# A change to a kernel

A Trainium2 kernel in raw Bass. Each change is traced through the code before it is run; then its result is given, and at the end why.

## The inputs

The reference program's inputs, by name, type and shape:

~~~text
L0_attn_hidden_states: float32 [4, 512, 256]
L0_attn_in_proj_w: float32 [1344, 256]
L0_attn_conv_w: float32 [768, 4]
L0_attn_conv_b: float32 [768]
L0_attn_dt_bias: float32 [64]
L0_attn_A_log: float32 [64]
L0_attn_D: float32 [64]
L0_attn_norm_w: float32 [512]
L0_attn_out_proj_w: float32 [256, 512]
L0_ffn_w_gate_up: float32 [2048, 256]
L0_ffn_w_proj: float32 [256, 1024]
~~~

## The kernel

This version passes the check below. Parts that the changes do not touch are left out, as marked.

~~~python
from contextlib import ExitStack
import numpy as np
import concourse.bass as bass
from concourse import mybir
F32 = mybir.dt.float32
F16 = mybir.dt.float16
BF16 = mybir.dt.bfloat16
ALU = mybir.AluOpType
ACT = mybir.ActivationFunctionType
P = 128
BATCH, SEQ, DM = 4, 512, 256
TPB = SEQ // P
TILES = BATCH * TPB
DIN, HEADS, STATE, TAPS = 512, 64, 128, 4
HD = DIN // HEADS
CONV = DIN + 2 * STATE
NCH = CONV // P
CB, CC = NCH - 2, NCH - 1
PROJ = DIN + CONV + HEADS
KT = DM // P
HID = 4 * DM
HALVES = HID // 512
HT = HID // P
GROUP = 64
EPS = 1e-5
EPS32 = float(np.finfo(np.float32).eps)
SIZES = [64, 32, 16, 8, 4, 2, 1]
LV = len(SIZES)
NSEG = LV + 1
SEG_END, SEG_START = LV - 1, LV
E_ALL, E_ONE = NSEG, NSEG + 1
ROUNDS = (NSEG + 2) // 2
DECAYS = range(2), range(2, ROUNDS)
XS2 = 2.0 ** 11
HS2 = 2.0 ** 10
_e = np.linspace(0.0, 1.0, 20001)[1:]
_z = _e / (2.0 + _e)
LOG1P = [float(c) for c in np.polynomial.polynomial.Polynomial.fit(_z * _z, np.log1p(_e) / _z, 5).convert().coef]
NQ = KT * 2 * HALVES + HT // 2
QR = 4
ITEMS = [[("level", l) for l in range(LV)] + [("off", 0)] * (i > 0) + [("state", 0)] * (i < TPB - 1)
         for i in range(TPB)]
FLAT = [(i, kind, l) for i in range(TPB) for kind, l in ITEMS[i]]
POOL_PRE = {1, 4}
N_ITEMS = len(FLAT)
def is_pre(kind, l):
    return kind == "state" or (kind == "level" and l < LV - 1)
def on_pool(kind, l):
    return kind == "level" and l in POOL_PRE
FIRST_OF = [sum(len(x) for x in ITEMS[:i]) for i in range(TPB + 1)]
PRE_AT = [sum(is_pre(k, l) for _, k, l in FLAT[:n]) for n in range(N_ITEMS + 1)]
PREP_AT = [sum(is_pre(k, l) and on_pool(k, l) for _, k, l in FLAT[:n]) for n in range(N_ITEMS + 1)]
PREV_AT = [PRE_AT[n] - PREP_AT[n] for n in range(N_ITEMS + 1)]
POST_AT = [sum(k != "state" for _, k, _ in FLAT[:n]) for n in range(N_ITEMS + 1)]
ST_AT = [sum(k == "state" for _, k, _ in FLAT[:n]) for n in range(N_ITEMS + 1)]
ITEM_OF_PRE = [n for n in range(N_ITEMS) if is_pre(FLAT[n][1], FLAT[n][2])]
N_PREP, N_PREV, N_POST, N_ST = PREP_AT[-1], PREV_AT[-1], POST_AT[-1], ST_AT[-1]
XR, TR = 4, 5
TURN_H, DOWN = 1, 3
GATE_UP = 2
TURN_Y, MAMBA = 4, 5
CB_NEXT = 5
SIDE, SHARES = 4, 5
FRONT = {(0, 1): [("turn_x", 0)], (0, 2): [("dt", 0), ("gate", 0)], (0, 3): [("gate", 1)],
         (0, 4): [("gate", 2), ("gate", 3)],
         (1, 0): [("conv", 0)], (1, 1): [("conv", 1)], (1, 3): [("decays", 0)], (1, 4): [("decays", 1)],
         (2, 0): [("conv", 2)], (2, 1): [("conv", 3)], (2, 3): [("conv", 4)],
         (3, 0): [("conv", 5)], (3, 1): [("back_x", 0)], (3, 2): [("back_x", 1)], (3, 3): [("back_x", 2)],
         (3, 4): [("back_x", 3), ("back_b", 0)]}
START = [("turn_x", 0), ("dt", 0), ("gate", 0), ("gate", 1), ("weights", 0), ("gate", 2), ("gate", 3),
         ("weights", 1), ("conv", 0), ("weights", 2), ("conv", 1), ("weights", 3), ("conv", 2), ("weights", 4),
         ("conv", 3), ("weights", 5), ("conv", 4), ("weights", 6), ("conv", 5), ("weights", 7), ("back_x", 0),
         ("back_x", 1), ("weights", 8), ("back_x", 2), ("back_x", 3), ("weights", 9), ("back_b", 0), ("weights", 10),
         ("decays", 0), ("weights", 11), ("decays", 1)]
WEIGHTS_AHEAD = 2
assert [k for part, k in START if part == "weights"] == list(range(NQ))
DT_STEPS = 12
def user_before(n, ring, uses):
    if n >= ring:
        return 0, n - ring
    return 1, max(m for m in range(uses) if m % ring == n % ring)
def constants():
    k = np.arange(P)[:, None]
    r = np.arange(P)[None, :]
    seg, blk = [], []
    for s in SIZES[:-1]:
        even = (r // s) % 2 == 0
        same = k // s == r // s
        seg.append(np.where(even, same & (k > r), same & (k <= r)))
    seg += [k > r, k <= r]
    for s in SIZES:
        blk.append(((k // s) % 2 == 0) & (r // s == k // s + 1))
    return np.concatenate([k == r] + seg + [k == k + 0 * r] + blk, axis=1).astype(np.float32)
N_CONST = P * (1 + NSEG + 1 + LV)
def build(nc, x_in, wi_in, wo_in, wf_in, cw_in, cb_in, dtb_in, alog_in, d_in, nw_in, const_in, out):
    with ExitStack() as ctx:
        def sb(name, shape, dt=F32):
            return ctx.enter_context(nc.sbuf_tensor(name, shape, dt))
        def sem(name):
            return ctx.enter_context(nc.semaphore(name))
        bank = [ctx.enter_context(nc.psum_tensor(f"bank{i}", [P, 512], F32)) for i in range(8)]
        GB, UB = bank[0], bank[1]
        SCAN = [bank[2], bank[3]]
        TB = [bank[4], bank[5]]
        MB, OB = bank[6], bank[7]
        wi = sb("wi", [P, KT, PROJ])
        wo = sb("wo", [P, DIN // P, DM])
        wq = sb("wq", [P, NQ, 512], BF16)
        groups = sb("groups", [P, P], BF16)
        cst = sb("cst", [P, N_CONST])
        convw = sb("convw", [P, NCH, TAPS])
        convb = sb("convb", [P, NCH])
        normw = sb("normw", [P, DIN // P])
        dtb = sb("dtb", [P, HEADS])
        aneg = sb("aneg", [P, HEADS])
        dskip = sb("dskip", [P, HEADS])
        mhalf = sb("mhalf", [P, TPB])
        ident = cst[:, 0:P]
        def segm(k):
            return cst[:, P * (1 + k):P * (2 + k)]
        ones = cst[:, P * (1 + NSEG):P * (2 + NSEG)]
        blkm = cst[:, P * (2 + NSEG):N_CONST].rearrange("p (l t) -> p l t", t=P)
        xall = sb("xall", [P, TILES, DM])
        stats = sb("stats", [P, TPB, 6])
        meanvar = sb("meanvar", [P, TPB, 3])
        vareps = sb("vareps", [P, TPB])
        rstd = sb("rstd", [P, TPB])
        xn = sb("xn", [P, TPB, DM])
        xnT = sb("xnT", [P, KT, SEQ])
        xhi = sb("xhi", [P, KT, 2 * SEQ], F16)
        xlo = sb("xlo", [P, KT, 2 * SEQ], F16)
        sgate = sb("sgate", [P, 2 * TPB, DIN])
        ca = sb("ca", [P, 2, SEQ])
        cb = sb("cb", [P, 2, SEQ])
        xcT = sb("xcT", [P, NCH, SEQ])
        xnat = sb("xnat", [P, TPB, DIN])
        bnat = sb("bnat", [P, TPB, STATE])
        dtraw = sb("dtraw", [P, TPB, HEADS])
        dneg = sb("dneg", [P, TPB, HEADS])
        dexp = sb("dexp", [P, TPB, HEADS])
        dz = sb("dz", [P, TPB, HEADS])
        dw = sb("dw", [P, TPB, HEADS])
        dacc = sb("dacc", [P, TPB, HEADS])
        dt_all = sb("dt_all", [P, 2 * TPB, HEADS])
        da_all = sb("da_all", [P, TPB, HEADS])
        expo = sb("expo", [P, 2 * TPB, NSEG + 2, HEADS])
        gmask = sb("gmask", [P, 2, LV, P])
        gdiag = sb("gdiag", [P, 2])
        coef = sb("coef", [P, 2, HEADS])
        xdt = sb("xdt", [P, 2, DIN])
        src = sb("src", [P, XR, DIN])
        res = sb("res", [P, TR, DIN])
        yacc = sb("yacc", [P, 2, DIN])
        state = sb("state", [P, DIN])
        hg = sb("hg", [P, DIN])
        hgT = sb("hgT", [P, DIN])
        hgss = sb("hgss", [P, 1])
        hgv = sb("hgv", [P, 1])
        hgr = sb("hgr", [P, 2])
        tf = sb("tf", [P, 2, 512])
        gjunk = sb("gjunk", [P, P])
        hh = sb("hh", [P, 2, HID])
        h, hn = hh[:, 0, :], hh[:, 1, :]
        hss = sb("hss", [P, 1])
        hv = sb("hv", [P, 1])
        hr = sb("hr", [P, 1])
        hhiT = sb("hhiT", [P, HID], F16)
        hloT = sb("hloT", [P, HID], F16)
        wstage = hh[:].rearrange("p a (b c) -> p (a b) c", c=512)
        wabs, wscale, wpos, wneg = (
            buf[:].rearrange("p a c -> p (a c)")[:, 0:QR * 256].bitcast(BF16).rearrange("p (b c) -> p b c", c=512)
            for buf in (yacc, tf, src, res))
        dden = dneg
        fout = sb("fout", [P, 2, DM])
        names = """x0_in xr_in wi_in wo_in wf_in small_in ident_in const_in
            groups_set mhalf_set aexp aneg_set wo_scaled
            q_cast q_abs q_sum q_scale q_pos q_neg q_dir q_hat q_diff q_done
            ln_stats ln_step ln_vareps ln_rstd ln_xn
            xnT_ps xnT_sb xhi_sb xlo_sb
            dt_ps dt_raw dt_neg dt_exp dt_step
            gate_ps gate_silu
            conv_ps conv_a conv_b conv_c conv_d conv_e conv_out
            xnat_ps xnat_sb
            seg_ps seg_exp one_exp g_ps bnat_ps bnat_sb g_diag g_masked xdt_sb coef_sb y_init
            pre_v pre_p item_ps post y_add state_decay state_new
            gu_ps ffn_silu ffn_h h_sumsq h_var h_rstd h_norm
            hT_ps hhi_sb hlo_sb ffn_ps ffn_out
            hg_sb hg_sumsq hg_var hg_rstd hgT_ps hgT_sb mamba_ps mamba_out
            out_ready out_stored""".split()
        s = {n: sem(n) for n in names}
        def heads(ap):
            return ap.rearrange("p (h q) -> p h q", q=HD)
        def decay(t4, k):
            e = expo[:, t4, k, :] if isinstance(t4, int) else \
                expo[:, bass.ds(t4, 1), k, :].rearrange("p o h -> p (o h)")
            return spread(e)
        def at_expo(bb, k, n):
            e = expo[:, 0:TPB] if isinstance(bb, int) and bb % 2 == 0 else \
                expo[:, TPB:2 * TPB] if isinstance(bb, int) else expo[:, bass.ds((bb % 2) * TPB, TPB)]
            return e[:, :, k:k + n, :].rearrange("p i k h -> p k i h")
        def spread(ap):
            return ap.unsqueeze(2).to_broadcast([P, HEADS, HD])
        def at_tile(buf, t):
            return buf[:, t, :] if isinstance(t, int) else buf[:, bass.ds(t, 1), :].rearrange("p o n -> p (o n)")
        def at_tiles(buf, t, n):
            return buf[:, t:t + n, :] if isinstance(t, int) else buf[:, bass.ds(t, n), :]
        def tokens(buf, k, t, n):
            return buf[:, k, t:t + n] if isinstance(t, int) else buf[:, k, bass.ds(t, n)]
        block = ctx.enter_context(nc.Block())
        @block.sync
        def _(sp):
            def bcast(v):
                return v.rearrange("(o n) -> o n", o=1).to_broadcast([P, HEADS])
            xr = x_in.rearrange("(t p) d -> p t d", p=P)
            sp.dma_start(xall[:, 0:TPB, :], xr[:, 0:TPB, :]).then_inc(s["x0_in"], 16)
            sp.dma_start(ident, const_in[:, 0:P]).then_inc(s["ident_in"], 16)
            sp.dma_start(wi[:], wi_in.rearrange("(k p) n -> p k n", p=P)).then_inc(s["wi_in"], 16)
            sp.dma_start(dtb[:], bcast(dtb_in)).then_inc(s["small_in"], 16)
            sp.dma_start(aneg[:], bcast(alog_in)).then_inc(s["small_in"], 16)
            sp.dma_start(convw[:], cw_in.rearrange("(c p) k -> p c k", p=P)).then_inc(s["small_in"], 16)
            sp.dma_start(convb[:], cb_in).then_inc(s["small_in"], 16)
            sp.dma_start(normw[:], nw_in).then_inc(s["small_in"], 16)
            sp.dma_start(dskip[:], bcast(d_in)).then_inc(s["small_in"], 16)
            sp.dma_start(wstage, wf_in[:, 0:QR, :]).then_inc(s["wf_in"], 16)
            sp.dma_start(cst[:, P:N_CONST], const_in[:, P:N_CONST]).then_inc(s["const_in"], 16)
            for r in range(1, NQ // QR):
                sp.wait_ge(s["q_abs"], QR * r)
                sp.dma_start(wstage, wf_in[:, QR * r:QR * (r + 1), :]).then_inc(s["wf_in"], 16)
            sp.dma_start(wo[:], wo_in.rearrange("(k p) n -> p k n", p=P)).then_inc(s["wo_in"], 16)
            sp.dma_start(xall[:, TPB:TILES, :], xr[:, TPB:TILES, :]).then_inc(s["xr_in"], 16)
            with sp.Fori(0, TILES) as t:
                sp.wait_ge(s["out_ready"], t + 1)
                sp.dma_start(out[bass.ds(t * P, P), :], at_tile(xall, t)).then_inc(s["out_stored"], 16)
            sp.wait_ge(s["out_stored"], 16 * TILES)
        @block.tensor
        def _(pe):
            mm = nc.tensor.matmul
            def front_a(bb):
                pe.wait_ge(s["ln_xn"], bb * TPB + TPB)
                for k in range(KT):
                    for i in range(TPB):
                        last = nc.tensor.transpose(TB[k][:, P * i:P * (i + 1)], xn[:, i, P * k:P * (k + 1)], ident)
                    last.then_inc(s["xnT_ps"], 1)
            def front_dt(bb):
                pe.wait_ge(s["xnT_sb"], bb * KT + KT)
                for i in range(TPB):
                    for k in range(KT):
                        last = mm(MB[:, HEADS * i:HEADS * (i + 1)], xnT[:, k, P * i:P * (i + 1)],
                                  wi[:, k, DIN + CONV:PROJ], start=k == 0, stop=k == KT - 1)
                last.then_inc(s["dt_ps"], 1)
            def front_gate(bb, i):
                if i >= 2:
                    pe.wait_ge(s["gate_silu"], bb * TPB + i - 1)
                for k in range(KT):
                    last = mm(bank[i % 2][:], xnT[:, k, P * i:P * (i + 1)], wi[:, k, 0:DIN],
                              start=k == 0, stop=k == KT - 1)
                last.then_inc(s["gate_ps"], 1)
            def channels(bb, c):
                if 2 <= c < CB:
                    pe.wait_ge(s["conv_d"], bb * NCH + c - 1)
                for k in range(KT):
                    last = mm(bank[c % 2][:], wi[:, k, DIN + P * c:DIN + P * (c + 1)], xnT[:, k, :],
                              start=k == 0, stop=k == KT - 1)
                last.then_inc(s["conv_ps"], 1)
            def back_x(bb, i):
                if i >= 2:
                    pe.wait_ge(s["xnat_sb"], bb * TPB + i - 1)
                for c in range(NCH - 2):
                    last = nc.tensor.transpose(TB[i % 2][:, P * c:P * (c + 1)], xcT[:, c, P * i:P * (i + 1)], ident)
                last.then_inc(s["xnat_ps"], 1)
            def back_b(bb):
                pe.wait_ge(s["xnat_sb"], bb * TPB + TPB - 1)
                for i in range(TPB):
                    last = nc.tensor.transpose(TB[0][:, P * i:P * (i + 1)], xcT[:, CB, P * i:P * (i + 1)], ident)
                last.then_inc(s["bnat_ps"], 1)
            def exponents(bb, rounds):
                da = da_all[:].rearrange("p i h -> p (i h)")
                for r in rounds:
                    if r >= 2:
                        pe.wait_ge(s["seg_exp"], bb * ROUNDS + r - 1)
                    for k in range(2 * r, min(2 * r + 2, NSEG + 1)):
                        n = TPB * HEADS * (k - 2 * r)
                        last = mm(TB[r % 2][:, n:n + TPB * HEADS], segm(k) if k < NSEG else ones, da,
                                  start=True, stop=True)
                    last.then_inc(s["seg_ps"], 1)
            def prepare(b, i):
                mm(OB[:, 0:P], xcT[:, CB, P * i:P * (i + 1)], xcT[:, CC, P * i:P * (i + 1)], start=True, stop=True)\
                    .then_inc(s["g_ps"], 1)
            def gate_up(b, i, q):
                if q == 1:
                    pe.wait_ge(s["ffn_h"], b * 2 * TPB + 2 * i + 1)
                for part, (dst, c0) in enumerate(((GB, 0), (UB, HALVES))):
                    n = 0
                    for half in (xhi, xlo):
                        for k in range(KT):
                            last = mm(dst[:], tokens(half, k, (b % 2) * SEQ + P * i, P), wq[:, 2 * HALVES * k + c0 + q, :],
                                      start=n == 0, stop=n == 2 * KT - 1)
                            n += 1
                last.then_inc(s["gu_ps"], 1)
            def scan_item(b, n, first):
                i, kind, l = FLAT[n]
                back, m = user_before(n, 2, N_ITEMS)
                if back == 0 or not first:
                    if FLAT[m][1] == "state":
                        pe.wait_ge(s["state_new"], (b - back) * N_ST + ST_AT[m + 1])
                    else:
                        pe.wait_ge(s["post"], (b - back) * N_POST + POST_AT[m + 1])
                if is_pre(kind, l):
                    if on_pool(kind, l):
                        pe.wait_ge(s["pre_p"], b * N_PREP + PREP_AT[n + 1])
                    else:
                        pe.wait_ge(s["pre_v"], b * N_PREV + PREV_AT[n + 1])
                    rhs = src[:, PRE_AT[n] % XR, :]
                elif kind == "level":
                    rhs = xdt[:, i % 2, :]
                else:
                    pe.wait_ge(s["state_new"], b * N_ST + i)
                    rhs = state[:]
                if kind == "level":
                    if l == 0:
                        pe.wait_ge(s["g_masked"], b * TPB + i + 1)
                    lhs = gmask[:, i % 2, l, :]
                elif kind == "off":
                    lhs = xcT[:, CC, P * i:P * (i + 1)]
                else:
                    lhs = bnat[:, i, :]
                mm(SCAN[n % 2][:], lhs, rhs, start=True, stop=True).then_inc(s["item_ps"], 1)
            def turn_h(t):
                pe.wait_ge(s["h_norm"], t + 1)
                for g in range(2):
                    for j in range(4):
                        c = 4 * g + j
                        last = nc.tensor.transpose(TB[g][:, P * j:P * (j + 1)], hn[:, P * c:P * (c + 1)], ident)
                    last.then_inc(s["hT_ps"], 1)
            def ffn_down(t):
                n = 0
                for g in range(2):
                    pe.wait_ge(s["hlo_sb"], 2 * t + g + 1)
                    for c in range(4 * g, 4 * g + 4):
                        for half in (hhiT, hloT):
                            last = mm(OB[:, 0:DM], half[:, P * c:P * (c + 1)],
                                      wq[:, KT * 2 * HALVES + c // 2, DM * (c % 2):DM * (c % 2 + 1)],
                                      start=n == 0, stop=n == 2 * HT - 1)
                            n += 1
                last.then_inc(s["ffn_ps"], 1)
            def turn_y(t):
                pe.wait_ge(s["hg_sb"], t + 1)
                for c in range(DIN // P):
                    last = nc.tensor.transpose(TB[0][:, P * c:P * (c + 1)], hg[:, P * c:P * (c + 1)], ident)
                last.then_inc(s["hgT_ps"], 1)
            def mamba_down(t):
                pe.wait_ge(s["hgT_sb"], t + 1)
                for c in range(DIN // P):
                    last = mm(MB[:, 0:DM], hgT[:, P * c:P * (c + 1)], wo[:, c, :], start=c == 0, stop=c == DIN // P - 1)
                last.then_inc(s["mamba_ps"], 1)
            def side(bb, i, j, first):
                if i > 0 and j == 0:
                    pe.wait_ge(s["ffn_h"], ((bb - 1) * TPB + i) * 2 + 2)
                for part, k in FRONT.get((i, j), []):
                    if part == "turn_x":
                        front_a(bb)
                    elif part == "dt":
                        if not first:
                            pe.wait_ge(s["mamba_out"], (bb - 1) * TPB)
                        front_dt(bb)
                    elif part == "gate":
                        if k == 0:
                            pe.wait_ge(s["ffn_h"], (bb - 1) * TPB * 2 + 2)
                        front_gate(bb, k)
                    elif part == "conv":
                        channels(bb, k)
                    elif part == "decays":
                        if k == 0:
                            pe.wait_ge(s["dt_step"], (bb + 1) * DT_STEPS)
                        exponents(bb, DECAYS[k])
                    elif part == "back_x":
                        back_x(bb, k)
                    elif part == "back_b":
# ... lines 379 to 430 left out
            def weights(c):
                pe.wait_ge(s["q_abs"], c + 1)
                if c >= 2:
                    pe.wait_ge(s["q_scale"], c - 1)
                mm(SCAN[c % 2][:], groups[:], wabs[:, c % QR, :], start=True, stop=True).then_inc(s["q_sum"], 1)
            pe.wait_ge(s["ident_in"], 16)
            for part, k in START:
                if part == "turn_x":
                    front_a(0)
                elif part == "dt":
                    pe.wait_ge(s["wi_in"], 16)
                    front_dt(0)
                elif part == "gate":
# ... lines 444 to 446 left out
                        pe.wait_ge(s["groups_set"], 3)
                    weights(k)
                elif part == "conv":
                    if k == 0:
                        pe.wait_ge(s["gate_silu"], TPB)
                    if k == CB:
                        pe.wait_ge(s["conv_d"], CB)
                    channels(0, k)
                elif part == "back_x":
                    if k == 0:
                        pe.wait_ge(s["xlo_sb"], KT)
                        pe.wait_ge(s["conv_out"], CB)
                    back_x(0, k)
                elif part == "back_b":
                    pe.wait_ge(s["conv_out"], CB + 1)
                    back_b(0)
                elif part == "decays":
                    if k == 0:
                        pe.wait_ge(s["bnat_sb"], 1)
                        pe.wait_ge(s["dt_step"], DT_STEPS)
                        pe.wait_ge(s["const_in"], 16)
                    exponents(0, DECAYS[k])
            pe.wait_ge(s["conv_out"], NCH)
            prepare(0, 0)
            pe.wait_ge(s["q_done"], NQ)
            pe.wait_ge(s["wo_scaled"], DIN // P)
            sequence(0, True, True)
            with pe.Fori(1, BATCH - 1) as b:
                sequence(b, False, True)
            sequence(BATCH - 1, False, False)
            turn_h(TILES - 1)
            pe.wait_ge(s["hg_sb"], TILES)
            ffn_down(TILES - 1)
            turn_y(TILES - 1)
            pe.wait_ge(s["mamba_out"], TILES - 1)
            mamba_down(TILES - 1)
        @block.scalar
        def _(act):
            def run(out_ap, in_ap, func, name, **kw):
                nc.scalar.activation(out_ap, in_ap, func, **kw).then_inc(s[name], 1)
            def front_a(bb):
                for k in range(KT):
                    act.wait_ge(s["xnT_ps"], bb * KT + k + 1)
                    run(xnT[:, k, :], TB[k][:], ACT.Copy, "xnT_sb")
                    run(tokens(xhi, k, (bb % 2) * SEQ, SEQ), TB[k][:], ACT.Copy, "xhi_sb", scale=XS2)
            def front_dt(bb):
                act.wait_ge(s["dt_neg"], bb + 1)
                run(dexp[:], dneg[:], ACT.Exp, "dt_exp")
            def front_gate(bb, i):
                act.wait_ge(s["gate_ps"], bb * TPB + i + 1)
                run(at_tile(sgate, (bb % 2) * TPB + i), bank[i % 2][:], ACT.Silu, "gate_silu")
            def taps(bb, c):
                act.wait_ge(s["conv_ps"], bb * NCH + c + 1)
                if c >= 2:
                    act.wait_ge(s["conv_out"], bb * NCH + c - 1)
                run(ca[:, c % 2, :], bank[c % 2][:], ACT.Identity, "conv_a",
                    scale=convw[:, c, 3:4], bias=convb[:, c:c + 1])
                run(cb[:, c % 2, 1:SEQ], bank[c % 2][:, 0:SEQ - 1], ACT.Copy, "conv_b", scale=convw[:, c, 2:3])
            def conv_silu(bb, c):
                act.wait_ge(s["conv_e"], bb * NCH + c + 1)
                run(xcT[:, c, :], ca[:, c % 2, :], ACT.Silu, "conv_out")
            def back_x(bb, i):
                act.wait_ge(s["xnat_ps"], bb * TPB + i + 1)
                run(xnat[:, i, :], TB[i % 2][:], ACT.Copy, "xnat_sb")
            def back_b(bb):
                act.wait_ge(s["bnat_ps"], bb + 1)
                run(bnat[:].rearrange("p i n -> p (i n)"), TB[0][:], ACT.Copy, "bnat_sb")
            def exponents(bb, rounds):
                for r in rounds:
                    n = min(2, NSEG + 1 - 2 * r)
                    act.wait_ge(s["seg_ps"], bb * ROUNDS + r + 1)
                    run(at_expo(bb, 2 * r, n), TB[r % 2][:, 0:n * TPB * HEADS].rearrange(
                        "p (k i h) -> p k i h", i=TPB, h=HEADS), ACT.Exp, "seg_exp")
                if r == 1:
                    run(at_expo(bb, E_ONE, 1), da_all[:].unsqueeze(1), ACT.Exp, "one_exp")
            def half(b, i, q):
                t = b * TPB + i
                act.wait_ge(s["gu_ps"], t * 2 + q + 1)
                run(tf[:, q, :], GB[:], ACT.Silu, "ffn_silu", scale=1.0 / XS2)
            def norm_h(b, i):
                t = b * TPB + i
                act.wait_ge(s["ffn_h"], t * 2 + 2)
                run(hn, h, ACT.Square, "h_sumsq", accum_out=hss[:])
                act.wait_ge(s["h_sumsq"], t + 1)
                k = XS2 / HS2
                run(hv[:], hss[:], ACT.Copy, "h_var", scale=k * k / HID / XS2 ** 2, bias=EPS32 * k * k)
            def scale_h(b, i):
                t = b * TPB + i
                act.wait_ge(s["h_rstd"], t + 1)
                run(hn, h, ACT.Copy, "h_norm", scale=hr[:])
            def split_h(t):
                for g in range(2):
                    act.wait_ge(s["hT_ps"], t * 2 + g + 1)
                    run(hhiT[:, 512 * g:512 * (g + 1)], TB[g][:], ACT.Copy, "hhi_sb")
            def norm_y(t):
                act.wait_ge(s["hg_sb"], t + 1)
                run(hgT[:], hg[:], ACT.Square, "hg_sumsq", accum_out=hgss[:])
                act.wait_ge(s["hg_sumsq"], t + 1)
                run(hgv[:], hgss[:], ACT.Copy, "hg_var", scale=1.0 / DIN, bias=EPS)
            def ffn_out(t, i, behind):
                act.wait_ge(s["ffn_ps"], t + 1)
                if behind:
                    act.wait_ge(s["out_ready"], t - 1)
                run(fout[:, i % 2, :], OB[:, 0:DM], ACT.Silu, "ffn_out", scale=1.0 / HS2)
            def turn_y(t):
                act.wait_ge(s["hgT_ps"], t + 1)
                run(hgT[:], TB[0][:], ACT.Copy, "hgT_sb")
            def side(bb, i, j):
                for part, k in FRONT.get((i, j), []):
                    if part == "turn_x":
                        front_a(bb)
                    elif part == "gate":
                        front_gate(bb, k)
                    elif part == "conv":
                        taps(bb, k)
                    elif part == "decays":
                        exponents(bb, DECAYS[k])
                    elif part == "back_x":
                        if k == 0:
                            act.wait_ge(s["y_init"], bb * TPB)
                        back_x(bb, k)
                    elif part == "back_b":
                        back_b(bb)
                    if part == "gate" and k == 1:
                        front_dt(bb)
                for part, k in FRONT.get((i, j - 1), []):
                    if part == "conv":
                        if k == CC:
                            act.wait_ge(s["item_ps"], bb * N_ITEMS)
                        conv_silu(bb, k)
            def sequence(b, first, more):
                for i in range(TPB):
                    t = b * TPB + i
                    tail = i > 0 or not first
                    half(b, i, 0)
                    if tail:
                        split_h(t - 1)
                    half(b, i, 1)
                    if tail:
                        ffn_out(t - 1, i - 1, i > 2 or not first)
                        norm_y(t - 1)
                        turn_y(t - 1)
                    for j in range(SHARES):
                        if more:
                            side(b + 1, i, j)
                        if j == 1:
                            norm_h(b, i)
                        if j == 2:
                            scale_h(b, i)
            def weights(c):
                if c % QR == 0:
                    act.wait_ge(s["wf_in"], c // QR * 16 + 16)
                if c >= QR:
                    act.wait_ge(s["q_sum"], c - QR + 1)
                run(wq[:, c, :], wstage[:, c % QR, :], ACT.Copy, "q_cast")
                run(wabs[:, c % QR, :], wstage[:, c % QR, :], ACT.Abs, "q_abs")
            for part, k in START:
                if part == "turn_x":
                    front_a(0)
                elif part == "dt":
                    act.wait_ge(s["small_in"], 16 * 6)
                    run(aneg[:], aneg[:], ACT.Exp, "aexp")
                    front_dt(0)
                    for c in range(WEIGHTS_AHEAD):
                        weights(c)
                elif part == "gate":
                    front_gate(0, k)
                elif part == "weights" and k + WEIGHTS_AHEAD < NQ:
                    weights(k + WEIGHTS_AHEAD)
                elif part == "conv":
                    taps(0, k)
                    if k > 0:
                        conv_silu(0, k - 1)
                elif part == "back_x":
                    if k == 0:
                        conv_silu(0, CC)
                    back_x(0, k)
                elif part == "back_b":
                    back_b(0)
                elif part == "decays":
                    exponents(0, DECAYS[k])
            sequence(0, True, True)
            with act.Fori(1, BATCH - 1) as b:
                sequence(b, False, True)
            sequence(BATCH - 1, False, False)
            split_h(TILES - 1)
            ffn_out(TILES - 1, TILES - 1, True)
            norm_y(TILES - 1)
            turn_y(TILES - 1)
        @block.gpsimd
        def _(pool):
            tt = nc.gpsimd.tensor_tensor
            def rsqrt(v, r, n_var, n_rstd, count):
                pool.wait_ge(s[n_var], count)
                tt(r, v, mhalf[:, 0:v.shape[1]], ALU.pow).then_inc(s[n_rstd], 1)
            def front_a(bb):
                rsqrt(vareps[:], rstd[:], "ln_vareps", "ln_rstd", bb + 1)
            def conv_add(bb, c):
                pool.wait_ge(s["conv_d"], bb * NCH + c + 1)
                tt(ca[:, c % 2, 1:SEQ], ca[:, c % 2, 1:SEQ], cb[:, c % 2, 1:SEQ], ALU.add).then_inc(s["conv_e"], 1)
            def pre(b, n, first):
                i, kind, l = FLAT[n]
                m = PRE_AT[n]
                if l == min(POOL_PRE):
                    pool.wait_ge(s["xdt_sb"], b * TPB + i + 1)
                    pool.wait_ge(s["seg_exp"], (b + 1) * ROUNDS)
                back, before = user_before(m, XR, N_PREV + N_PREP)
                if back == 0 or not first:
                    pool.wait_ge(s["item_ps"], (b - back) * N_ITEMS + ITEM_OF_PRE[before] + 1)
                tt(heads(src[:, m % XR, :]), heads(xdt[:, i % 2, :]), decay((b % 2) * TPB + i, l),
                   ALU.mult).then_inc(s["pre_p"], 1)
            def start_y(b, i):
                t = b * TPB + i
                pool.wait_ge(s["coef_sb"], t + 1)
                pool.wait_ge(s["xnat_sb"], t + 1)
                tt(heads(yacc[:, i % 2, :]), heads(xnat[:, i, :]), spread(coef[:, i % 2, :]),
                   ALU.mult).then_inc(s["y_init"], 1)
            def gate_y(t, i, gates):
                tt(hg[:], yacc[:, i % 2, :], at_tile(sgate, gates), ALU.mult).then_inc(s["hg_sb"], 1)
            def norm_y(t, i):
                rsqrt(hgv[:], hgr[:, i % 2:i % 2 + 1], "hg_var", "hg_rstd", t + 1)
            def join(t, i):
                pool.wait_ge(s["mamba_out"], t + 1)
                tt(at_tile(xall, t), at_tile(xall, t), fout[:, i % 2, :], ALU.add).then_inc(s["out_ready"], 1)
            def side(bb, i, j):
                for part, k in FRONT.get((i, j), []):
                    if part == "conv":
                        conv_add(bb, k)
            def sequence(b, first, more):
                for i in range(TPB):
                    t = b * TPB + i
                    lo, hi = FIRST_OF[i], FIRST_OF[i + 1]
                    tail = i > 0 or not first
                    pres = [n for n in range(lo, hi) if is_pre(*FLAT[n][1:]) and on_pool(*FLAT[n][1:])]
                    pre(b, pres.pop(0), first)
                    start_y(b, i)
                    for n in range(lo, hi):
                        kind = FLAT[n][1]
                        if pres and pres[0] <= n + 2:
                            pre(b, pres.pop(0), first)
                        if kind == "state":
                            if i > 0:
                                pool.wait_ge(s["item_ps"], b * N_ITEMS + n)
                                tt(heads(state[:]), heads(state[:]), decay((b % 2) * TPB + i, E_ALL),
                                   ALU.mult).then_inc(s["state_decay"], 1)
                        else:
                            r = POST_AT[n]
                            pool.wait_ge(s["post"], b * N_POST + r + 1)
                            if n == lo:
                                pool.wait_ge(s["y_init"], t + 1)
                            else:
                                pool.wait_ge(s["y_add"], b * N_POST + r)
                            tt(yacc[:, i % 2, :], yacc[:, i % 2, :], res[:, r % TR, :], ALU.add)\
                                .then_inc(s["y_add"], 1)
                        if n == lo and tail:
                            gate_y(t - 1, i - 1, (b % 2) * TPB + i - 1 if i > 0 else ((b + 1) % 2) * TPB + TPB - 1)
                        if n == lo + TURN_Y and tail:
                            norm_y(t - 1, i - 1)
                        if n == lo + MAMBA + 2 and tail:
                            join(t - 1, i - 1)
                        if n == lo + 1 and i == 0 and more:
                            front_a(b + 1)
                        if more and 0 <= n - lo - SIDE < SHARES - 1:
                            side(b + 1, i, n - lo - SIDE)
                        if n == lo + SIDE + 1:
                            rsqrt(hv[:], hr[:], "h_var", "h_rstd", t + 1)
                    if more:
                        side(b + 1, i, SHARES - 1)
                    pool.wait_ge(s["y_add"], b * N_POST + POST_AT[hi])
            nc.gpsimd.memset(mhalf[:], -0.5).then_inc(s["mhalf_set"], 1)
            pool.wait_ge(s["mhalf_set"], 1)
            front_a(0)
            for part, k in START:
                if part == "conv":
                    conv_add(0, k)
                elif part == "weights":
                    j = k % QR
                    pool.wait_ge(s["q_neg"], k + 1)
                    tt(wpos[:, j, :], wpos[:, j, :], wneg[:, j, :], ALU.subtract).then_inc(s["q_dir"], 1)
                    pool.wait_ge(s["q_dir"], k + 1)
                    tt(wpos[:, j, :], wpos[:, j, :], wscale[:, j, :], ALU.mult).then_inc(s["q_hat"], 1)
            pool.wait_ge(s["xr_in"], 16)
            sequence(0, True, True)
            with pool.Fori(1, BATCH - 1) as b:
                sequence(b, False, True)
            sequence(BATCH - 1, False, False)
            gate_y(TILES - 1, TILES - 1, (BATCH - 1) % 2 * TPB + TPB - 1)
            norm_y(TILES - 1, TILES - 1)
            join(TILES - 1, TILES - 1)
        @block.vector
        def _(dve):
            v = nc.vector
            stt = v.scalar_tensor_tensor
            def front_stats(bb):
                for i in range(TPB):
                    v.bn_stats(stats[:, i, :], at_tile(xall, bb * TPB + i)).then_inc(s["ln_stats"], 1)
            def front_var(bb):
                dve.wait_ge(s["ln_stats"], bb * TPB + TPB)
                step = [0]
                def chain(ins):
                    step[0] += 1
                    ins.then_inc(s["ln_step"], 1)
                    dve.wait_ge(s["ln_step"], bb * 6 + step[0])
# ... lines 750 to 757 left out
            def front_xn(bb):
                dve.wait_ge(s["ln_rstd"], bb + 1)
                for i in range(TPB):
                    v.tensor_scalar(xn[:, i, :], at_tile(xall, bb * TPB + i), meanvar[:, i, 0:1], rstd[:, i:i + 1],
                                    ALU.subtract, ALU.mult).then_inc(s["ln_xn"], 1)
            def front_xlo(bb):
                for k in range(KT):
                    dve.wait_ge(s["xhi_sb"], bb * KT + k + 1)
                    stt(tokens(xlo, k, (bb % 2) * SEQ, SEQ), TB[k][:], XS2, tokens(xhi, k, (bb % 2) * SEQ, SEQ),
                        ALU.mult, ALU.subtract).then_inc(s["xlo_sb"], 1)
            def front_dt(bb):
                dve.wait_ge(s["dt_ps"], bb + 1)
                v.tensor_tensor(dtraw[:], MB[:, 0:TPB * HEADS].rearrange("p (i h) -> p i h", h=HEADS),
                                dtb[:].unsqueeze(1).to_broadcast([P, TPB, HEADS]), ALU.add).then_inc(s["dt_raw"], 1)
                dve.wait_ge(s["dt_raw"], bb + 1)
                stt(dneg[:], dtraw[:], -1.0, dtraw[:], ALU.mult, ALU.min).then_inc(s["dt_neg"], 1)
# ... lines 774 to 796 left out
            def conv_taps(bb, c):
                dve.wait_ge(s["conv_b"], bb * NCH + c + 1)
                for j, (tap, name) in enumerate(((1, "conv_c"), (0, "conv_d"))):
                    sh = TAPS - 1 - tap
                    stt(ca[:, c % 2, sh:SEQ], bank[c % 2][:, 0:SEQ - sh], convw[:, c, tap:tap + 1],
                        ca[:, c % 2, sh:SEQ], ALU.mult, ALU.add).then_inc(s[name], 1)
                    if j == 0:
                        dve.wait_ge(s["conv_c"], bb * NCH + c + 1)
# ... lines 805 to 817 left out
            def pre(b, n, first):
                i, kind, l = FLAT[n]
                m = PRE_AT[n]
                e = SEG_END if kind == "state" else l
                back, before = user_before(m, XR, N_PREV + N_PREP)
                if back == 0 or not first:
                    dve.wait_ge(s["item_ps"], (b - back) * N_ITEMS + ITEM_OF_PRE[before] + 1)
                v.tensor_tensor(heads(src[:, m % XR, :]), heads(xdt[:, i % 2, :]), decay((b % 2) * TPB + i, e),
                                ALU.mult).then_inc(s["pre_v"], 1)
            def half(b, i, q):
                t = b * TPB + i
                dve.wait_ge(s["ffn_silu"], t * 2 + q + 1)
                v.tensor_tensor(h[:, 512 * q:512 * (q + 1)], tf[:, q, :], UB[:], ALU.mult).then_inc(s["ffn_h"], 1)
            def split_h(t):
                for g in range(2):
                    dve.wait_ge(s["hhi_sb"], t * 2 + g + 1)
                    v.tensor_tensor(hloT[:, 512 * g:512 * (g + 1)], TB[g][:], hhiT[:, 512 * g:512 * (g + 1)],
                                    ALU.subtract).then_inc(s["hlo_sb"], 1)
            def mamba_out(t, i):
                dve.wait_ge(s["hg_rstd"], t + 1)
                dve.wait_ge(s["ffn_out"], t + 1)
                dve.wait_ge(s["mamba_ps"], t + 1)
                stt(fout[:, i % 2, :], MB[:, 0:DM], hgr[:, i % 2:i % 2 + 1], fout[:, i % 2, :],
                    ALU.mult, ALU.mult).then_inc(s["mamba_out"], 1)
            def side(bb, i, j):
                for part, k in FRONT.get((i, j), []):
                    if part == "turn_x":
                        front_xlo(bb)
                    elif part == "dt":
                        front_dt(bb)
                    elif part == "conv":
                        conv_taps(bb, k)
# ... lines 850 to 908 left out
            def weight_signs(c):
                j = c % QR
                dve.wait_ge(s["q_sum"], c + 1)
                if c >= QR:
                    dve.wait_ge(s["q_done"], c - QR + 1)
                v.tensor_scalar(wscale[:, j, :], SCAN[c % 2][:], 1.0 / GROUP, 1e-8, ALU.mult, ALU.max)\
                    .then_inc(s["q_scale"], 1)
                dve.wait_ge(s["q_scale"], c + 1)
                stt(wpos[:, j, :], wscale[:, j, :], above, wq[:, c, :], ALU.mult, ALU.is_lt).then_inc(s["q_pos"], 1)
                stt(wneg[:, j, :], wscale[:, j, :], -above, wq[:, c, :], ALU.mult, ALU.is_gt).then_inc(s["q_neg"], 1)
            def weight_values(c):
                j = c % QR
                dve.wait_ge(s["q_hat"], c + 1)
                v.tensor_tensor(wpos[:, j, :], wpos[:, j, :], wq[:, c, :], ALU.subtract).then_inc(s["q_diff"], 1)
                dve.wait_ge(s["q_diff"], c + 1)
                v.tensor_tensor(wq[:, c, :], wq[:, c, :], wpos[:, j, :], ALU.add).then_inc(s["q_done"], 1)
            v.memset(groups[:], 0.0).then_inc(s["groups_set"], 1)
            dve.wait_ge(s["groups_set"], 1)
            for g in range(P // GROUP):
                at = slice(GROUP * g, GROUP * (g + 1))
                v.memset(groups[at, at], 1.0).then_inc(s["groups_set"], 1)
            dve.wait_ge(s["x0_in"], 16)
            for part, k in START:
                if part == "turn_x":
# ... lines 933 to 936 left out
                elif part == "dt":
                    dve.wait_ge(s["small_in"], 16 * 6)
                    front_dt(0)
                    dve.wait_ge(s["aexp"], 1)
# ... lines 941 to 948 left out
                elif part == "conv":
                    conv_taps(0, k)
            weight_values(NQ - 2)
            weight_values(NQ - 1)
            dve.wait_ge(s["const_in"], 16)
            dve.wait_ge(s["wo_in"], 16)
            for c in range(DIN // P):
                v.tensor_scalar(wo[:, c, :], wo[:, c, :], normw[:, c:c + 1], None, ALU.mult).then_inc(s["wo_scaled"], 1)
            dve.wait_ge(s["xr_in"], 16)
            prepare(0, 0)
            sequence(0, True, True)
# ... lines 960 to 964 left out
def kernel(**inputs):
# ... lines 966 to 986 left out
    for name, v in arrays.items():
        v = np.ascontiguousarray(v)
        maps[f"in_{name}"] = v
        aps.append(nc.dram_tensor(f"in_{name}", v.shape, mybir.dt.from_np(v.dtype), kind="ExternalInput").ap())
    o = nc.dram_tensor("out_0", (BATCH * SEQ, DM), F32, kind="ExternalOutput").ap()
# ... lines 992 to 995 left out
~~~

## The check

Each version is built for the chip and then run in the instruction-level simulator with its race detector on. The run must end, and the outputs must be finite and agree with the reference within bounds. A version can fail by a data race, a semaphore race, a deadlock, NaN or inf, wrong values, a read of memory that it has not written, or a refusal by the build. The simulator fills memory that was never written with NaN and refuses most reads of bytes that still belong to an earlier tile.

## Change 1, to the kernel above

~~~diff
--- before.py
+++ after.py
@@ -221,11 +221,13 @@
             sp.dma_start(convb[:], cb_in).then_inc(s["small_in"], 16)
             sp.dma_start(normw[:], nw_in).then_inc(s["small_in"], 16)
             sp.dma_start(dskip[:], bcast(d_in)).then_inc(s["small_in"], 16)
-            sp.dma_start(wstage, wf_in[:, 0:QR, :]).then_inc(s["wf_in"], 16)
+            for r in range(2):
+                sp.dma_start(wstage[:, 2 * r:2 * r + 2, :], wf_in[:, 2 * r:2 * r + 2, :]).then_inc(s["wf_in"], 16)
             sp.dma_start(cst[:, P:N_CONST], const_in[:, P:N_CONST]).then_inc(s["const_in"], 16)
-            for r in range(1, NQ // QR):
-                sp.wait_ge(s["q_abs"], QR * r)
-                sp.dma_start(wstage, wf_in[:, QR * r:QR * (r + 1), :]).then_inc(s["wf_in"], 16)
+            for r in range(2, NQ // 2):
+                j = 2 * r % QR
+                sp.wait_ge(s["q_abs"], 2 * r + 2 - QR)
+                sp.dma_start(wstage[:, j:j + 2, :], wf_in[:, 2 * r:2 * r + 2, :]).then_inc(s["wf_in"], 16)
             sp.dma_start(wo[:], wo_in.rearrange("(k p) n -> p k n", p=P)).then_inc(s["wo_in"], 16)
             sp.dma_start(xall[:, TPB:TILES, :], xr[:, TPB:TILES, :]).then_inc(s["xr_in"], 16)
             with sp.Fori(0, TILES) as t:
@@ -594,8 +596,8 @@
                         if j == 2:
                             scale_h(b, i)
             def weights(c):
-                if c % QR == 0:
-                    act.wait_ge(s["wf_in"], c // QR * 16 + 16)
+                if c % 2 == 0:
+                    act.wait_ge(s["wf_in"], c // 2 * 16 + 16)
                 if c >= QR:
                     act.wait_ge(s["q_sum"], c - QR + 1)
                 run(wq[:, c, :], wstage[:, c % QR, :], ACT.Copy, "q_cast")
~~~

### Trace

1. The diff, in order.
   - Hunk 1a (sync queue): the single load of `wstage` from `wf_in[:, 0:QR, :]` becomes two loads of two chunks each. Buffer `wstage` (a view of `hh`), semaphore `wf_in`, +16 each.
   - Hunk 1b (sync queue): the loop `range(1, NQ // QR)` with whole-buffer refills becomes `range(2, NQ // 2)` with half-buffer refills, `j = 2 * r % QR`. The wait changes from `QR * r` to `2 * r + 2 - QR` on `q_abs`.
   - Hunk 2 (scalar, `weights`): the wait on `wf_in` comes at each even `c`, with threshold `c // 2 * 16 + 16`.

2. Constants. KT = 256/128 = 2, HID = 1024, HALVES = 2, HT = 8. NQ = 2*2*2 + 8/2 = 12, and QR = 4. Before, there were 3 loads of four chunks. Now r = 0, 1 come up front and r = 2..5 in the loop, so there are 6 loads of two chunks, covering 0-1, 2-3, 4-5, 6-7, 8-9 and 10-11. All 12 chunks are loaded once. The final `wf_in` is 96.

3. Shapes and slots. `wstage` comes from `hh` [P, 2, 1024] regrouped to [P, 4, 512] F32. The slice `wstage[:, 2 * r:2 * r + 2, :]` is [P, 2, 512], and the source `wf_in[:, 2 * r:2 * r + 2, :]` has the same middle count. For r = 2, 3, 4, 5 the value j is 4%4 = 0, 6%4 = 2, 8%4 = 0, 10%4 = 2. Scalar reads slot `c % QR`: chunk 4 in slot 0, 7 in slot 3, 10 in slot 2, 11 in slot 3. These agree. Partitions stay in dim 0, and every access stays inside the tensor. No dtype cast occurs within the staging copy, since the unchanged destination was loaded from the same source before. Nothing here is illegal for a DMA issued from SP.

4. Can a refill overwrite a slot still being read? The wait is `sp.wait_ge(s["q_abs"], 2 * r + 2 - QR)`.
   - r = 2: waits 2, so the Abs of chunks 0 and 1 has completed; slots 0 and 1 are refilled.
   - r = 3: waits 4, so chunks 2 and 3 are done; slots 2 and 3.
   - r = 5: waits 8, so chunks 6 and 7 are done; slots 2 and 3.
   The other reader is the Copy that raises `q_cast`, issued just before the Abs on the same engine; the Trainium skill describes the ScalarE queue as strict FIFO, and the former refill leaned on this same `q_abs` increment. The counts give each refill exactly the two chunks it replaces, so the write-after-read side is ordered by these numbers.

5. Does the new order deadlock? Scalar at c = 0 needs 16, which the unconditioned load supplies. At c = 2 it needs 32, also unconditioned. At c = 4 it needs 48, from load r = 2, which needs `q_abs` 2, already reached. At c = 10 it needs 96, from r = 5, needing `q_abs` 8, reached after c = 7. Loads of `wo` and the rest of `xall` follow r = 5 in the queue, and their waits come after the weights. No cycle appears.

6. What does each `wf_in` threshold prove? Before the change, load r waited for `q_abs` = 4r, and chunk 4(r-1) could only be taken after `wf_in` = 16r. Therefore each load had delivered its whole 16 before the next was issued. One load at a time was in flight on this semaphore, and every threshold belonged to one load.

7. Now the first trips. Loads r = 0 and r = 1 are issued back to back:
   `for r in range(2):` ... `.then_inc(s["wf_in"], 16)`
   There is no wait between them. Scalar then runs `act.wait_ge(s["wf_in"], c // 2 * 16 + 16)`, which is 16 at c = 0. Is 16 reached only by load 0? Each load's +16 is the sum of increments from the engines that carry it. Both access patterns have 128 partitions in the slowest dim, so by the Trainium skill's DMA page each load spreads over 16 engines, with +1 from each. Load 0 may have 12 engines finished while load 1 has 4; the sum is 16 with four engines' shares of chunks 0 and 1 not landed. That page says completion is not FIFO per issuing engine, and it names precisely this case, two DMAs in flight sharing a semaphore.

8. Does some other wait close it? Before the wait at c = 0, scalar passes `small_in` at 96. Those six loads are queued before the staging loads and say nothing about the latter. `x0_in`, reached indirectly through `xnT_ps`, is likewise earlier. `const_in` is queued after the staging loads, but scalar does not wait for it here. The lines between, `aexp` and `front_dt(0)`, wait for `dt_neg`, which comes from compute. Nothing ties scalar to the full completion of load 0 except the shared count, so the question stays open against the code.

9. A middle trip. Load r = 2 is issued once `q_abs` reaches 2, which needs only `wf_in` = 16. Load 1 may still be in flight. Scalar's wait of 32 at c = 2 can therefore be met by increments of load 1 together with load 2. At c = 4, 48 can mix loads 2 and 3: load 3 needs `q_abs` = 4, which does not require 48.

10. The last trip. Load 5 is the last on this semaphore, and 96 is the total of all six, so c = 10 is sound. The wait of 80 at c = 8 is not: load 5 needs `q_abs` = 8, which does not require 80, so loads 4 and 5 can overlap.

11. `small_in` as a contrast: six loads share it, but all readers wait for 96, the whole sum, so no mixture can satisfy it early. That pattern is sound, and `wf_in` no longer resembles it.

12. Other users of the bytes. `h` and `hn` alias `wstage`; their first write is in `sequence(0, ...)` on vector after chunk processing, and 96 on `wf_in` precedes the last casts. The parts of `sequence` on vector are partly left out, but the diff does not touch this ordering.

13. Weighing. Slots, shapes and counts close. The fault is that thresholds 16, 32, 48, 64 and 80 on `wf_in` can each be met by increments of two unordered loads. The first is the wait of 16 at c = 0, present whatever the timing, as loads 0 and 1 are issued with nothing between. The consequence would be a read of unlanded bytes in `wstage`, which could instead be reported as a data race, but the ambiguous wait itself is met earlier. The forecast is a semaphore race on `wf_in`.

Verdict before the run: it fails with a semaphore race (chance of passing: 7 in 100).

### Result

The version failed with a semaphore race.

~~~text
SemaphoreRace: Activation (I-1729) waits for semaphore $104 wf_in >= 16, which can be met by SP (I-61) (incremented it to 16) and also by SP (I-62) (incremented it to 32): on hardware the wait may pass after either.
~~~

## Why change 1 failed

Another version passed the same check. Against the failing version:

~~~diff
--- before.py
+++ after.py
@@ -72,6 +72,7 @@
          ("conv", 3), ("weights", 5), ("conv", 4), ("weights", 6), ("conv", 5), ("weights", 7), ("back_x", 0),
          ("back_x", 1), ("weights", 8), ("back_x", 2), ("back_x", 3), ("weights", 9), ("back_b", 0), ("weights", 10),
          ("decays", 0), ("weights", 11), ("decays", 1)]
+WF_IN = "wf_even_in", "wf_odd_in"
 WEIGHTS_AHEAD = 2
 assert [k for part, k in START if part == "weights"] == list(range(NQ))
 DT_STEPS = 12
@@ -172,7 +173,7 @@
             for buf in (yacc, tf, src, res))
         dden = dneg
         fout = sb("fout", [P, 2, DM])
-        names = """x0_in xr_in wi_in wo_in wf_in small_in ident_in const_in
+        names = """x0_in xr_in wi_in wo_in wf_even_in wf_odd_in small_in ident_in const_in
             groups_set mhalf_set aexp aneg_set wo_scaled
             q_cast q_abs q_sum q_scale q_pos q_neg q_dir q_hat q_diff q_done
             ln_stats ln_step ln_vareps ln_rstd ln_xn
@@ -222,12 +223,14 @@
             sp.dma_start(normw[:], nw_in).then_inc(s["small_in"], 16)
             sp.dma_start(dskip[:], bcast(d_in)).then_inc(s["small_in"], 16)
             for r in range(2):
-                sp.dma_start(wstage[:, 2 * r:2 * r + 2, :], wf_in[:, 2 * r:2 * r + 2, :]).then_inc(s["wf_in"], 16)
+                sp.dma_start(wstage[:, 2 * r:2 * r + 2, :], wf_in[:, 2 * r:2 * r + 2, :])\
+                    .then_inc(s[WF_IN[r % 2]], 16)
             sp.dma_start(cst[:, P:N_CONST], const_in[:, P:N_CONST]).then_inc(s["const_in"], 16)
             for r in range(2, NQ // 2):
                 j = 2 * r % QR
                 sp.wait_ge(s["q_abs"], 2 * r + 2 - QR)
-                sp.dma_start(wstage[:, j:j + 2, :], wf_in[:, 2 * r:2 * r + 2, :]).then_inc(s["wf_in"], 16)
+                sp.dma_start(wstage[:, j:j + 2, :], wf_in[:, 2 * r:2 * r + 2, :])\
+                    .then_inc(s[WF_IN[r % 2]], 16)
             sp.dma_start(wo[:], wo_in.rearrange("(k p) n -> p k n", p=P)).then_inc(s["wo_in"], 16)
             sp.dma_start(xall[:, TPB:TILES, :], xr[:, TPB:TILES, :]).then_inc(s["xr_in"], 16)
             with sp.Fori(0, TILES) as t:
@@ -597,7 +600,7 @@
                             scale_h(b, i)
             def weights(c):
                 if c % 2 == 0:
-                    act.wait_ge(s["wf_in"], c // 2 * 16 + 16)
+                    act.wait_ge(s[WF_IN[c // 2 % 2]], c // 4 * 16 + 16)
                 if c >= QR:
                     act.wait_ge(s["q_sum"], c - QR + 1)
                 run(wq[:, c, :], wstage[:, c % QR, :], ACT.Copy, "q_cast")
~~~

The message names `wf_in >= 16` on Activation, and SP I-61 and I-62, the two loads of `for r in range(2):`, issued with no wait between them. Both add 16 to `wf_in`, taking it to 16 and then 32. The wait at c = 0, `act.wait_ge(s["wf_in"], c // 2 * 16 + 16)`, is for 16, and increments from either load can count towards it.

The deciding rule is in the message and in the Trainium skill's DMA page: each engine posts its own +1, completion is not FIFO per issuing engine, and two DMAs in flight sharing a semaphore can satisfy a wait before the first has landed. A chip would be harmed too: `q_cast` and `q_abs` could read parts of chunks 0 and 1 that have not landed.

In the passing kernel one load was in flight at a time: load r waited for `q_abs` at 4r, which required `wf_in` at 16r.

The repair alternates two semaphores through `WF_IN[r % 2]`, and the wait uses `WF_IN[c // 2 % 2]` with thresholds 16, 32, 48. Load 2 needs `q_abs` 2, which follows the even wait of 16; load 3 needs 4, after the odd 16; loads 4 and 5 need 6 and 8, after even 32 and odd 32. Each semaphore has one load in flight, so this cures the race.

The trace in hindsight. The forecast was right. Step 7 decided it, with step 8 finding no other wait that covers load 0; step 6 gave the protection that was lost. Step 12 is loose, since vector first writes `h`, while `hn` is first written by scalar, in `norm_h`. The result confirms the wait of 16 with loads 0 and 1. The later mixtures in steps 9, 10 and 13 (32, 48, 64 and 80) recount as possible, but no run shows them, since the first report stops there; the passing version has none of them. Its pass also agrees with steps 3 to 5 on slots, the `q_abs` refill thresholds and the absence of a deadlock, as those lines are unchanged apart from the semaphores and the threshold of scalar's wait. Step 12 leaned partly on left-out vector code, without weight in the verdict.

To carry over. When one DMA load is split into several, or refills are allowed to run ahead, check for each intermediate threshold that the next load on the same semaphore cannot be issued until that threshold has been waited for or the increments that it counts have all arrived; otherwise give each load that can be in flight its own semaphore.
